# A change to a kernel

A Trainium2 kernel in Tile. Each change is traced through the code before it is run; then its result is given, and at the end why.

## The inputs

From the reference program:

~~~python
kernel_name = 'mk_hybrid_d2_jaxref_r8_e64ec9'
~~~

The reference program's inputs, by name, type and shape:

~~~text
L0_attn_a_hidden_states: float32 [4, 1024, 128]
L0_attn_a_Wq: float32 [128, 128]
L0_attn_a_Wf: float32 [128, 128]
L0_attn_a_Wi: float32 [128, 128]
L0_attn_a_Wo: float32 [128, 128]
L0_attn_b_Wq: float32 [128, 128]
L0_attn_b_Wk: float32 [128, 128]
L0_attn_b_Wv: float32 [128, 1024]
L0_attn_b_Wo: float32 [1024, 128]
L0_ffn_gate_weight: float32 [8, 128]
L0_ffn_ln_gamma: float32 [128]
L0_ffn_ln_beta: float32 [128]
L0_ffn_wi: float32 [8, 128, 512]
L0_ffn_wo: float32 [8, 512, 128]
L0_ffn_conf_w1: float32 [64, 128]
L0_ffn_conf_b1: float32 [64]
L0_ffn_conf_w2: float32 [1, 64]
L0_ffn_conf_b2: float32 [1]
L0_ffn_comp_w: float32 [1, 128]
L0_ffn_comp_b: float32 [1]
L1_attn_a_Wq: float32 [128, 128]
L1_attn_a_bq: float32 [128]
L1_attn_a_Wk: float32 [128, 128]
L1_attn_a_bk: float32 [128]
L1_attn_a_Wv: float32 [128, 128]
L1_attn_a_bv: float32 [128]
L1_attn_a_Wo: float32 [128, 128]
L1_attn_a_bo: float32 [128]
L1_attn_b_W_attn: float32 [128, 384]
L1_attn_b_b_attn: float32 [384]
L1_attn_b_W_proj: float32 [128, 128]
L1_attn_b_b_proj: float32 [128]
L1_attn_b_temperature: float32 [1]
L1_ffn_w1_w: float32 [512, 128]
L1_ffn_w1_s: float32 [512]
L1_ffn_w2_w: float32 [512, 128]
L1_ffn_w2_s: float32 [512]
L1_ffn_h1_w: float32 [512, 512]
L1_ffn_h1_s: float32 [512]
L1_ffn_h2_w: float32 [512, 512]
L1_ffn_h2_s: float32 [512]
L1_ffn_w3_w: float32 [128, 512]
L1_ffn_w3_s: float32 [128]
~~~

## The kernel

This version passes the check below. Parts that the changes do not touch are left out, as marked.

~~~python
# ... lines 1 to 5 stand in the diff
from concourse import mybir
from concourse._compat import with_exitstack
# ... lines 8 to 13 stand in the diff
P = 128
B, T = 4, 1024
NB = T // P
NT = B * NB
H = 16
DK = P // H
# ... lines 20 to 34 stand in the diff
        make_identity(nc, self.ident)
# ... lines 36 to 41 stand in the diff
        return self.ps2.tile([P, 1024], F32, tag="banks", name="banks")
    def evacuate(self, out, in_):
        self.turn += 1
        if self.turn % 2:
            self.nc.scalar.copy(out, in_)
        else:
            self.nc.vector.tensor_copy(out, in_)
    def transpose(self, dst, srcs):
        for i in range(0, len(srcs), 4):
            part = srcs[i : i + 4]
            ps = self.bank()
            for j, src in enumerate(part):
                self.nc.tensor.transpose(ps[:, j * P : (j + 1) * P], src, self.ident)
            n = len(part) * P
            self.evacuate(dst[:, i * P : i * P + n], ps[:, :n])
    def layernorm(self, pool, dst, src, n):
        nc = self.nc
        stats = pool.tile([P, n, 6], F32, tag="ln_stats", name="ln_stats")
# ... lines 60 to 67 left out
        nc.vector.reciprocal(r, r)
# ... lines 69 to 71 left out
        nc.vector.tensor_scalar(c, c, -0.5, 1.5, ALU.mult, ALU.add)
        nc.vector.tensor_mul(r, r, c)
        for t in range(n):
            nc.vector.tensor_scalar(
                dst[:, t, :], src[:, t, :], mv[:, t, 0:1], r[:, t : t + 1], ALU.subtract, ALU.mult
            )
    def normed(self, pool, b):
        xn = pool.tile([P, NB, P], F32, tag="xn", name="xn")
        self.layernorm(pool, xn, self.x[:, b * NB : (b + 1) * NB, :], NB)
        xnT = pool.tile([P, T], F32, tag="xnT", name="xnT")
        self.transpose(xnT, [xn[:, t, :] for t in range(NB)])
        return xnT
    def load(self, pool, name, ap, engine=None):
        t = pool.tile(list(ap.shape), F32, tag=name, name=name)
        (engine or self.nc.sync).dma_start(t, ap)
        return t
    def add_to_x(self, t, ps):
        self.nc.vector.tensor_add(self.x[:, t, :], self.x[:, t, :], ps)
def gated_linear_attention(k: Core, wqf_d, wi_d, wo_rep_d, x_d):
    nc, tc = k.nc, k.tc
    scale = DK ** (-0.5)
    with tc.tile_pool(name="gla_w", bufs=1) as wp, tc.tile_pool(name="gla", bufs=2) as pool:
        for b in range(B):
            nc.sync.dma_start(
                k.x[:, b * NB : (b + 1) * NB, :],
                x_d[b].rearrange("(t p) d -> p t d", p=P),
            )
            if b == 0:
                wqf = k.load(wp, "gla_wqf", wqf_d, nc.scalar)
                wi = k.load(wp, "gla_wi", wi_d, nc.scalar)
                wo_rep = k.load(wp, "gla_wo", wo_rep_d, nc.scalar)
        wi_rep = wp.tile([P, DK, P], F32, name="wi_rep")
        cols = wi.rearrange("p (h j) -> p h j", j=DK)
# ... lines 105 to 109 left out
        for b in range(B):
            xnT = k.normed(pool, b)
            sm = pool.tile([P, NB, 2, P], F32, tag="sm", name="sm")
            for t in range(0, NB, 2):
# ... lines 114 to 123 left out
                nmax = pool.tile([P, 4], F32, tag="nmax", name="nmax")
# ... lines 125 to 127 left out
                for g in range(4):
                    nc.scalar.activation(
                        e[:, g, :], logits[:, g, :], AF.Exp, bias=nmax[:, g : g + 1],
                        accum_out=ssum[:, g : g + 1],
# ... lines 132 to 136 left out
            qT = pool.tile([P, T], F32, tag="qT", name="qT")
# ... lines 138 to 140 left out
            kT = pool.tile([P, T], F32, tag="kT", name="kT")
# ... lines 142 to 169 left out
class Experts:
    def __init__(self, k: Core, pool, gateT_d, gamma_d, beta_d, wi_d, wo_d):
        nc = k.nc
        self.gateT = k.load(pool, "gateT", gateT_d)
        self.gamma = k.load(pool, "gamma", gamma_d.partition_broadcast(P))
        self.beta = k.load(pool, "beta", beta_d.partition_broadcast(P))
        self.wi = pool.tile([P, NE, NI], F32, name="moe_wi")
        self.wo = pool.tile([P, NE, NI // P, P], F32, name="moe_wo")
        for e in range(0, NE, 2):
            nc.sync.dma_start(self.wi[:, e : e + 2, :], wi_d[e : e + 2].rearrange("e p i -> p e i"))
            for j in (e, e + 1):
                nc.sync.dma_start(self.wo[:, j], wo_d[j].rearrange("(c p) h -> p c h", p=P))
        self.less = pool.tile([P, NE], F32, name="less")
        nc.gpsimd.iota(
            self.less, [[1, NE]], base=-NE, channel_multiplier=0, allow_small_or_imprecise_dtypes=True
        )
        self.spare = pool.tile([P, NT], F32, name="spare")
        nc.gpsimd.iota(
            self.spare, [[P, NT]], base=NSLOT, channel_multiplier=1, allow_small_or_imprecise_dtypes=True
        )
        self.before = pool.tile([P, P], F32, name="before")
        nc.gpsimd.affine_select(
            out=self.before, in_=k.ones, pattern=[[1, P]], compare_op=ALU.is_ge, fill=0.0,
            base=-1, channel_multiplier=-1,
        )
        self.carry = pool.tile([P, NE, NT], F32, name="carry")
        nc.gpsimd.memset(self.carry, 1.0)
        nc.gpsimd.memset(self.carry[:, :, 0:1], 0.0)
        self.zero = pool.tile([P, 4 * P], F32, name="zero")
        nc.gpsimd.memset(self.zero, 0.0)
def mixture_of_experts(k: Core, m: Experts, dram, name):
# ... lines 201 to 203 left out
    for i in range(4):
        rows = slots[i * 512 : (i + 1) * 512, :]
        nc.scalar.dma_start(rows.rearrange("(p a) f -> p (a f)", a=4), m.zero)
    with tc.tile_pool(name=f"moe_{name}", bufs=1) as pool, tc.tile_pool(name=f"moe2_{name}", bufs=2) as p2:
        tok = pool.tile([P, NT, P], F32, name="tok")
        lg_ps = k.bank()
        for b in range(B):
            cut = slice(b * NB, (b + 1) * NB)
# ... lines 212 to 223 left out
            for t in range(NB):
                at = (b * NB + t) * NE
# ... lines 226 to 229 left out
        shape = [P, NT, NE]
# ... lines 231 to 236 left out
        first = pool.tile(shape, F32, name="first")
# ... lines 238 to 250 left out
        before = k.bank()
        nc.tensor.matmul(before[:, : NT * NE], lhsT=m.before, rhs=flat, start=True, stop=True)
        count = k.bank()
# ... lines 254 to 269 left out
        nc.vector.tensor_scalar(keep, rank, float(CAP), None, ALU.is_lt)
        nc.vector.tensor_mul(weight, weight, keep)
        base = pool.tile([P, NT], F32, name="base")
        nc.vector.tensor_scalar(base, who, float(NE), float(CAP), ALU.add, ALU.mult)
        to = pool.tile([P, NT], F32, name="to")
        nc.vector.tensor_add(to, base, rank)
        nc.vector.tensor_sub(to, to, m.spare)
        nc.vector.tensor_mul(to, to, keep)
        nc.vector.tensor_add(to, to, m.spare)
        to_i = pool.tile([P, NT], I32, name="to_i")
        nc.vector.tensor_copy(to_i, to)
        nc.vector.tensor_mul(rank, rank, keep)
        nc.vector.tensor_add(base, base, rank)
        from_i = pool.tile([P, NT], I32, name="from_i")
        nc.vector.tensor_copy(from_i, base)
        for t in range(NT):
            nc.gpsimd.indirect_dma_start(
                out=slots,
                out_offset=bass.IndirectOffsetOnAxis(ap=to_i[:, t : t + 1], axis=0),
# ... lines 289 to 291 left out
        for e in range(NE):
            rows = slice(e * CAP, (e + 1) * CAP)
            given = p2.tile([P, CAP // P, P], F32, tag="given", name="given")
            nc.sync.dma_start(given, slots[rows, :].rearrange("(a p) f -> p a f", p=P))
            givenT = p2.tile([P, CAP], F32, tag="givenT", name="givenT")
            k.transpose(givenT, [given[:, a, :] for a in range(CAP // P)])
            hps = k.banks()
# ... lines 299 to 308 left out
            ops = k.bank()
            for a in range(CAP // P):
                for c in range(NI // P):
                    nc.tensor.matmul(
                        ops[:, a * P : (a + 1) * P],
                        lhsT=hid[:, c, a * P : (a + 1) * P],
                        rhs=m.wo[:, e, c, :],
                        start=(c == 0),
                        stop=(c == NI // P - 1),
                    )
            answer = p2.tile([P, CAP // P, P], F32, tag="answer", name="answer")
            nc.vector.tensor_copy(answer.rearrange("p a f -> p (a f)"), ops[:, :CAP])
            nc.scalar.dma_start(answers[rows, :].rearrange("(a p) f -> p a f", p=P), answer)
        for t in range(NT):
            got = p2.tile([P, P], F32, tag="got", name="got", bufs=4)
            nc.gpsimd.indirect_dma_start(
                out=got,
                out_offset=None,
                in_=answers,
                in_offset=bass.IndirectOffsetOnAxis(ap=from_i[:, t : t + 1], axis=0),
            )
# ... lines 330 to 488 stand in the diff
        wq = k.load(wp, "ra_wq", wq_d)
        wqs = k.load(wp, "ra_wqs", wqs_d)
        wkkv = k.load(wp, "ra_wkkv", wkkv_d)
        bq = k.load(wp, "ra_bq", bq_d)
        bqs = k.load(wp, "ra_bqs", bqs_d)
        bkkv = k.load(wp, "ra_bkkv", bkkv_d)
        wo = k.load(wp, "ra_wo", wo_d)
        bo = k.load(wp, "ra_bo", bo_d)
        cosT = k.load(wp, "ra_cosT", cosT_d, nc.scalar)
        sinT = k.load(wp, "ra_sinT", sinT_d, nc.scalar)
        cos = k.load(wp, "ra_cos", cos_d, nc.scalar)
        sin = k.load(wp, "ra_sin", sin_d, nc.scalar)
        block = k.load(wp, "ra_block", block_d, nc.scalar)
        for b in range(B):
            xnT = k.normed(pool, b)
            qT = pool.tile([P, T], F32, tag="qT", name="qT")
            for c in range(2):
                cut = slice(c * 512, (c + 1) * 512)
                ps = k.banks()
                for i, w in enumerate((wq, wqs)):
                    nc.tensor.matmul(
                        ps[:, i * 512 : (i + 1) * 512], lhsT=w, rhs=xnT[:, cut], start=True, stop=True
                    )
                other = pool.tile([P, 512], F32, tag="other", name="other")
                nc.vector.scalar_tensor_tensor(qT[:, cut], ps[:, :512], bq, cosT[:, cut], ALU.add, ALU.mult)
                nc.vector.scalar_tensor_tensor(other, ps[:, 512:], bqs, sinT[:, cut], ALU.add, ALU.mult)
                nc.gpsimd.tensor_add(qT[:, cut], qT[:, cut], other)
            kk = pool.tile([P, NB, P], F32, tag="kk", name="kk")
            ks = pool.tile([P, NB, P], F32, tag="ks", name="ks")
            v = pool.tile([P, NB, P], F32, tag="v", name="v")
            for t in range(NB):
                ps = k.bank()
                nc.tensor.matmul(
                    ps[:, : 3 * P], lhsT=xnT[:, t * P : (t + 1) * P], rhs=wkkv, start=True, stop=False
                )
                nc.tensor.matmul(ps[:, : 3 * P], lhsT=k.ones[0:1, :], rhs=bkkv, start=False, stop=True)
                nc.vector.tensor_mul(kk[:, t, :], ps[:, :P], cos[:, t, :])
                nc.vector.tensor_mul(ks[:, t, :], ps[:, P : 2 * P], sin[:, t, :])
                nc.scalar.copy(v[:, t, :], ps[:, 2 * P : 3 * P])
            nc.gpsimd.tensor_add(kk, kk, ks)
            ps = k.bank()
            for t in range(NB):
                nc.tensor.matmul(
                    ps[:, :P], lhsT=v[:, t, :], rhs=kk[:, t, :], start=(t == 0), stop=(t == NB - 1)
# ... lines 533 to 535 left out
            ps = k.bank()
            nc.tensor.matmul(ps[:, :P], lhsT=vk, rhs=wo, start=True, stop=True)
            kvo = pool.tile([P, P], F32, tag="kvo", name="kvo")
            k.evacuate(kvo, ps[:, :P])
            for t in range(NB):
                ps = k.bank()
                nc.tensor.matmul(
                    ps[:, :P], lhsT=qT[:, t * P : (t + 1) * P], rhs=kvo, start=True, stop=False
                )
                nc.tensor.matmul(ps[:, :P], lhsT=k.ones[0:1, :], rhs=bo, start=False, stop=True)
                k.add_to_x(b * NB + t, ps[:, :P])
class Dense:
    def __init__(self, k: Core, pool, w1_d, s1_d, w2_d, s2_d, h1_d, t1_d, h2_d, t2_d, w3_d, s3_d):
        nc = k.nc
        self.w1 = k.load(pool, "ff_w1", w1_d)
        self.w2 = k.load(pool, "ff_w2", w2_d)
        self.s1 = k.load(pool, "ff_s1", s1_d)
        self.s2 = k.load(pool, "ff_s2", s2_d)
        self.h1 = k.load(pool, "ff_h1", h1_d.rearrange("(c p) o -> p c o", p=P))
        self.t1 = k.load(pool, "ff_t1", t1_d)
        self.h2 = k.load(pool, "ff_h2", h2_d.rearrange("(c p) o -> p c o", p=P))
        self.t2 = k.load(pool, "ff_t2", t2_d)
        self.w3 = k.load(pool, "ff_w3", w3_d.rearrange("(c p) o -> p c o", p=P))
        s3 = k.load(pool, "ff_s3", s3_d.partition_broadcast(P))
        nc.vector.tensor_mul(self.w3, self.w3, s3.unsqueeze(1).to_broadcast([P, NH // P, P]))
def dense_layer(k: Core, f: Dense, name, out_d=None):
    nc, tc = k.nc, k.tc
    nc_h = NH // P
    with tc.tile_pool(name=f"ff_{name}", bufs=2) as pool:
        for b in range(B):
            xnT = k.normed(pool, b)
            for half in range(2):
                cols = xnT[:, half * 512 : (half + 1) * 512]
                h = pool.tile([P, nc_h, 512], F32, tag="h", name="h")
                for o in range(nc_h):
                    ps = k.banks()
                    for i, w in enumerate((f.w1, f.w2)):
                        nc.tensor.matmul(
                            ps[:, i * 512 : (i + 1) * 512], lhsT=w[:, o * P : (o + 1) * P], rhs=cols,
# ... lines 575 to 577 left out
                    nc.scalar.activation(gate, ps[:, :512], AF.Silu, scale=f.s1[:, o : o + 1])
                    nc.vector.scalar_tensor_tensor(
                        h[:, o, :], ps[:, 512:], f.s2[:, o : o + 1], gate, ALU.mult, ALU.mult
                    )
                for w, s in ((f.h1, f.t1), (f.h2, f.t2)):
                    nxt = pool.tile([P, nc_h, 512], F32, tag="h", name="h")
                    for o in range(nc_h):
                        ps = k.bank()
# ... lines 586 to 590 left out
                        nc.scalar.activation(nxt[:, o, :], ps, AF.Gelu, scale=s[:, o : o + 1])
                    h = nxt
                ps = k.bank()
                for t in range(4):
                    for c in range(nc_h):
                        nc.tensor.matmul(
                            ps[:, t * P : (t + 1) * P], lhsT=h[:, c, t * P : (t + 1) * P], rhs=f.w3[:, c, :],
                            start=(c == 0), stop=(c == nc_h - 1),
                        )
                at = b * NB + half * 4
                rows = k.x[:, at : at + 4, :]
                nc.vector.tensor_add(
                    rows.rearrange("p t d -> p (t d)"), rows.rearrange("p t d -> p (t d)"), ps
                )
                if out_d is not None:
                    nc.sync.dma_start(
                        out_d[b, half * 512 : (half + 1) * 512, :].rearrange("(t p) d -> p t d", p=P), rows
                    )
@with_exitstack
def kernel_body(ctx: ExitStack, tc: tile.TileContext, a: dict, out: bass.AP):
# ... lines 611 to 633 stand in the diff
    return v.reshape(-1, P).T
def _rotary_tables():
    freqs = (1.0 / np.float32(10000.0) ** np.arange(0, DK, 2, dtype=np.float32)).astype(np.float32)
    angles = np.arange(T, dtype=np.float32)[:, None] * freqs[None, :]
    cos = np.repeat(np.cos(angles), 2, axis=1)
    sin = np.repeat(np.sin(angles), 2, axis=1) * np.tile(np.float32([-1.0, 1.0]), DK // 2)
    return np.tile(cos, (1, H)).astype(np.float32), np.tile(sin, (1, H)).astype(np.float32)
def _layout(i):
    cos, sin = _rotary_tables()
    by_tile = lambda t: t.reshape(NB, P, P).transpose(1, 0, 2)
    block = np.kron(np.eye(H), np.ones((DK, DK))) / math.sqrt(DK)
# ... lines 645 to 650 stand in the diff
        "gla_wi": i["L0_attn_a_Wi"],
        "gla_wo": np.broadcast_to(wo, (H, DK, DK, P)).reshape(P, DK, P),
        "gateT": i["L0_ffn_gate_weight"].T,
        "gamma": i["L0_ffn_ln_gamma"],
        "beta": i["L0_ffn_ln_beta"],
        "moe_wi": i["L0_ffn_wi"],
        "moe_wo": i["L0_ffn_wo"],
        "ca_wq": i["L0_attn_b_Wq"],
        "ca_wk": i["L0_attn_b_Wk"],
        "ca_wv": i["L0_attn_b_Wv"],
        "ca_wo": i["L0_attn_b_Wo"],
        "ra_wq": ra["Wq"],
        "ra_bq": ra["bq"][:, None],
        "ra_wqs": _swapped(ra["Wq"]),
        "ra_bqs": _swapped(ra["bq"])[:, None],
        "ra_wkkv": np.concatenate([ra["Wk"], _swapped(ra["Wk"]), ra["Wv"]], axis=1),
        "ra_bkkv": np.concatenate([ra["bk"], _swapped(ra["bk"]), ra["bv"]])[None, :],
        "ra_wo": ra["Wo"],
        "ra_bo": ra["bo"][None, :],
        "ra_cosT": cos.T,
        "ra_sinT": sin.T,
        "ra_cos": by_tile(cos),
        "ra_sin": by_tile(sin),
        "ra_block": block.astype(np.float32),
        "aa_wq": wa[:, :P],
        "aa_wk": wa[:, P : 2 * P],
        "aa_wv": wa[:, 2 * P :],
        "aa_bq": ba[:P, None],
        "aa_bk": ba[P : 2 * P, None],
        "aa_bv": ba[None, 2 * P :],
# ... lines 681 to 686 stand in the diff
        "ff_s2": _columns(i["L1_ffn_w2_s"]),
        "ff_h1": i["L1_ffn_h1_w"].T,
        "ff_t1": _columns(i["L1_ffn_h1_s"]),
        "ff_h2": i["L1_ffn_h2_w"].T,
        "ff_t2": _columns(i["L1_ffn_h2_s"]),
        "ff_w3": i["L1_ffn_w3_w"].T,
        "ff_s3": i["L1_ffn_w3_s"],
    }
    return {n: np.ascontiguousarray(v) for n, v in a.items()}
def kernel(**inputs):
    import concourse.bacc as bacc
    from concourse.bass_utils import run_bass_kernel_spmd
    laid = _layout({n: np.asarray(v) for n, v in inputs.items()})
    nc = bacc.Bacc("TRN2", target_bir_lowering=False, num_devices=1)
    arrays, args = {}, {}
    for name, v in laid.items():
        arrays[f"in_{name}_dram"] = v
        args[name] = nc.dram_tensor(
            f"in_{name}_dram", v.shape, mybir.dt.from_np(v.dtype), kind="ExternalInput"
        ).ap()
    out = nc.dram_tensor("out_0_dram", (B, T, P), F32, kind="ExternalOutput").ap()
# ... lines 708 to 711 left out
~~~

## The check

Each version is built for the chip and then run in the instruction-level simulator with its race detector on. The run must end, and the outputs must be finite and agree with the reference within bounds. A version can fail by a data race, a semaphore race, a deadlock, NaN or inf, wrong values, a read of memory that it has not written, or a refusal by the build. The simulator fills memory that was never written with NaN and refuses most reads of bytes that still belong to an earlier tile. Tile gives a tile its slot at its first write; tiles of one tag take their slots in the order in which the code first writes them, while other ready work may be reordered; a deadlock over slots is found when the kernel is built.

## Change 1, to the kernel above

~~~diff
--- before.py
+++ after.py
@@ -1,5 +1,5 @@
 import math
-from contextlib import ExitStack
+from contextlib import ExitStack, contextmanager
 import numpy as np
 import concourse.bass as bass
 import concourse.tile as tile
@@ -8,6 +8,8 @@
 from concourse.masks import make_identity
 F32 = mybir.dt.float32
 I32 = mybir.dt.int32
+F32R = mybir.dt.float32r
+BF16 = mybir.dt.bfloat16
 AF = mybir.ActivationFunctionType
 ALU = mybir.AluOpType
 AX = mybir.AxisListType
@@ -20,15 +22,13 @@
 NE, CAP, NI = 8, 256, 512
 NSLOT = NE * CAP
 NH = 512
+NEAR = 2 * NB + 4
 EPS = 1e-5
 BIG = 1e30
 class Core:
     def __init__(self, ctx: ExitStack, tc: tile.TileContext):
         self.tc, self.nc = tc, tc.nc
         nc = tc.nc
-        psum = bass.MemoryType.PSUM
-        self.ps2 = ctx.enter_context(tc.tile_pool(name="ps2", bufs=2, space=psum))
-        self.ps1 = ctx.enter_context(tc.tile_pool(name="ps1", bufs=4, space=psum))
         self.const = ctx.enter_context(tc.tile_pool(name="const", bufs=1))
         self.x = self.const.tile([P, NT, P], F32, name="x")
         self.ident = self.const.tile([P, P], F32, name="ident")
@@ -36,6 +36,14 @@
         self.ones = self.const.tile([P, P], F32, name="ones")
         nc.gpsimd.memset(self.ones, 1.0)
         self.turn = 0
+    @contextmanager
+    def psum(self, name, singles, doubles):
+        space = bass.MemoryType.PSUM
+        with (
+            self.tc.tile_pool(name=f"{name}_ps1", bufs=singles, space=space) as self.ps1,
+            self.tc.tile_pool(name=f"{name}_ps2", bufs=doubles, space=space) as self.ps2,
+        ):
+            yield
     def bank(self):
         return self.ps1.tile([P, 512], F32, tag="bank", name="bank")
     def banks(self):
@@ -330,159 +338,370 @@
             nc.vector.scalar_tensor_tensor(
                 x[:, t, :], got, weight[:, t : t + 1], x[:, t, :], ALU.mult, ALU.add
             )
-def softmax_attention(
-    k: Core, name, dv, wq, wk, wv, wo, scale, mask, slopes=None, bq=None, bk=None, bv=None, bo=None
-):
+class Pairs:
+    def __init__(self, k: Core, pool, dram, name, held, near):
+        nc = k.nc
+        self.k, self.name, self.at, self.held = k, name, near, held
+        self.rows = near + 4 * DK
+        self.q = [pool.tile([P, T], F32R, name=f"{name}_q{i}") for i in range(held)]
+        self.k_ = [pool.tile([P, T], F32R, name=f"{name}_k{i}") for i in range(held)]
+        for t in self.q:
+            nc.gpsimd.memset(t.bitcast(F32), 0.0)
+        for t in self.k_:
+            nc.vector.memset(t.bitcast(F32), 1.0)
+        self.images = [
+            [dram.tile([H, DK, 4, T], F32, name=f"{name}_{s}{i}") for s in "qk"] for i in range(2)
+        ]
+    def lay_out(self, b, which, hi, lo):
+        rows = self.images[b % 2][which].rearrange("h d a t -> (h d) a t")
+        for a in range(4):
+            part = (lo if a >= 2 else hi) if which == 0 else (lo if a % 2 else hi)
+            self.k.nc.sync.dma_start(rows[:, a, :], part.bitcast(F32))
+    def load(self, n):
+        b, p = divmod(n, H // 2)
+        for which, tiles in ((0, self.q), (1, self.k_)):
+            for g in range(2):
+                at = 64 * g + self.at
+                self.k.nc.sync.dma_start(
+                    tiles[n % self.held].bitcast(F32)[at : at + 4 * DK, :],
+                    self.images[b % 2][which][2 * p + g].rearrange("d a t -> (d a) t"),
+                )
+    def product(self, out, n, g, queries, keys, stationary, last, stop=True):
+        rows = slice(64 * g, 64 * g + self.rows + 2 * last)
+        q = self.q[n % self.held][rows, queries]
+        kk = self.k_[n % self.held][rows, keys]
+        lhsT, rhs = (q, kk) if stationary == "q" else (kk, q)
+        self.k.nc.tensor.matmul(out, lhsT=lhsT, rhs=rhs, start=True, stop=stop, skip_group_check=True)
+    def maxima(self, n, pool, mask, steps):
+        k, nc = self.k, self.k.nc
+        nm = pool.tile([P, 2, 2, NB], F32, tag="nm", name="nm", bufs=3)
+        for i, c in steps:
+            cols = min(512, (i + 1) * P - 512 * c)
+            for g in range(2):
+                ps = k.bank()
+                own = i < 4 * (c + 1)
+                self.product(
+                    ps[:, :cols], n, g, slice(i * P, (i + 1) * P), slice(512 * c, 512 * c + cols),
+                    "q", False, not (own and callable(mask)),
+                )
+                to = nm[:, c, g, i : i + 1]
+                if own and not callable(mask):
+                    junk = pool.tile([P, 512], F32, tag="junk", name="junk")
+                    nc.vector.tensor_tensor_reduce(
+                        junk[:, :cols], ps[:, :cols], mask[:, 512 - cols :], -1.0, 3e38, ALU.add, ALU.min, to
+                    )
+                    continue
+                if own:
+                    mask(ps[:, cols - P : cols], g)
+                nc.vector.tensor_reduce(to, ps[:, :cols], AX.X, ALU.max, negate=True)
+            yield
+        nc.vector.tensor_tensor(nm[:, 0, :, 4:], nm[:, 0, :, 4:], nm[:, 1, :, 4:], ALU.min)
+        ps = k.bank()
+        nc.tensor.transpose(ps[:16, :P], nm[:, 0].rearrange("p g i -> p (g i)"), k.ident)
+        hi = pool.tile([16, P], F32R, tag="nm_hi", name="nm_hi")
+        nc.scalar.copy(hi, ps[:16, :P])
+        lo = pool.tile([16, P], F32R, tag="nm_lo", name="nm_lo")
+        nc.vector.tensor_sub(lo, ps[:16, :P], hi.bitcast(F32))
+        for g in range(2):
+            for r, part in enumerate((hi, lo)):
+                at = 64 * g + self.rows + r
+                nc.sync.dma_start(
+                    self.q[n % self.held].bitcast(F32)[at : at + 1, :].rearrange("o (i c) -> o i c", c=P),
+                    part.bitcast(F32)[g * NB : (g + 1) * NB, :],
+                )
+BY_QUERY = [(i, c) for i in range(NB) for c in range(i // 4 + 1)]
+BY_KEY = [(c, j) for c in range(2) for j in range(4 * c + 4)]
+def softmax_attention(k: Core, pairs: Pairs, pool, work, ps_e, scale, mask, prologue, group, consume):
+    nc = k.nc
+    per = H // 2
+    count = B * per
+    def all_maxima():
+        for n in range(count):
+            yield from pairs.maxima(n, pool, mask, BY_QUERY)
+    ahead = all_maxima()
+    def step():
+        next(ahead, None)
+    prologue(0)
+    for n in range(4):
+        pairs.load(n)
+    for _ in range(len(BY_QUERY) * 3 // 2 * group):
+        step()
+    late = None
+    for first in range(0, count, group):
+        if first % per == 2:
+            if first // per + 1 < B:
+                prologue(first // per + 1)
+        for n in range(first + 4, first + 4 + group):
+            if n < count:
+                pairs.load(n)
+        for c, j in BY_KEY:
+            start = max(j * P, c * 512)
+            w = (c + 1) * 512 - start
+            es = []
+            for n in range(first, first + group):
+                ps = ps_e.tile([P, 2, 512], F32, tag="scores", name="scores")
+                for g in range(2):
+                    pairs.product(
+                        ps[:, g, :w], n, g, slice(start, start + w), slice(j * P, (j + 1) * P), "k", True
+                    )
+                e = work.tile([P, 2, 512], F32, tag="e", name="e")
+                nc.scalar.activation(e[:, :, :w], ps[:, :, :w], AF.Exp, scale=scale)
+                if j >= 4 * c:
+                    nc.gpsimd.affine_select(
+                        out=e[:, :, :P], in_=e[:, :, :P], pattern=[[0, 2], [1, P]],
+                        compare_op=ALU.is_ge, fill=0.0, base=0, channel_multiplier=-1,
+                    )
+                es.append(e)
+                step()
+            if late is not None:
+                consume(*late)
+            late = (first, c, j, es)
+    consume(*late)
+    step()
+def add_projection(k: Core, pool, first, count, ctxt, wo, bo=None):
+    nc = k.nc
+    n = ctxt.shape[2] // P
+    for i in range(count):
+        cT = pool.tile([P, n * P], F32, tag="cT", name="cT")
+        k.transpose(cT, [ctxt[:, i, c * P : (c + 1) * P] for c in range(n)])
+        ps = k.bank()
+        for c in range(n):
+            nc.tensor.matmul(
+                ps[:, :P], lhsT=cT[:, c * P : (c + 1) * P], rhs=wo[:, c, :],
+                start=(c == 0), stop=(c == n - 1 and bo is None),
+            )
+        if bo is not None:
+            nc.tensor.matmul(ps[:, :P], lhsT=k.ones[0:1, :], rhs=bo, start=False, stop=True)
+        k.add_to_x(first + i, ps[:, :P])
+def causal_attention(k: Core, dram, wq_d, wk_d, wv_d, wo_d):
     nc, tc = k.nc, k.tc
-    nchunk = H * dv // P
-    width = 256 if dv * H > P else P
-    held = width // dv
-    per = 512 // width
+    dv = 64
+    space = bass.MemoryType.PSUM
     with (
-        tc.tile_pool(name=f"{name}_b", bufs=1) as one,
-        tc.tile_pool(name=f"{name}_s", bufs=2) as two,
-        tc.tile_pool(name=f"{name}_w", bufs=3) as work,
+        tc.tile_pool(name="ca", bufs=1) as one,
+        tc.tile_pool(name="ca_s", bufs=2) as two,
+        tc.tile_pool(name="ca_e", bufs=4) as work,
+        k.psum("ca", 2, 2),
+        tc.tile_pool(name="ca_pse", bufs=1, space=space) as ps_e,
     ):
-        own = one.tile([P, H], F32, name="own")
+        wq = k.load(one, "ca_wq", wq_d)
+        wk = k.load(one, "ca_wk", wk_d)
+        wv = k.load(one, "ca_wv", wv_d)
+        wo = k.load(one, "ca_wo", wo_d.rearrange("(c p) n -> p c n", p=P))
+        mask = one.tile([P, 512], F32, name="mask")
+        nc.gpsimd.memset(mask, 0.0)
         nc.gpsimd.affine_select(
-            out=own, in_=k.ones[:, :H], pattern=[[-DK, H]], compare_op=ALU.is_ge, fill=0.0,
-            base=0, channel_multiplier=1,
+            out=mask, in_=mask, pattern=[[-1, 512]], compare_op=ALU.is_ge, fill=-BIG,
+            base=512 - P, channel_multiplier=1,
         )
-        nc.gpsimd.affine_select(
-            out=own, in_=own, pattern=[[DK, H]], compare_op=ALU.is_ge, fill=0.0,
-            base=DK - 1, channel_multiplier=-1,
-        )
-        for b in range(B):
+        pairs = Pairs(k, one, dram, "ca", 5, 1)
+        vs = [one.tile([P, NB, 4, dv + 1], F32, name=f"v{i}") for i in range(2)]
+        for v in vs:
+            nc.gpsimd.memset(v[:, :, :, dv : dv + 1], 1.0)
+        normal = {}
+        def prologue(b):
             xnT = k.normed(two, b)
-            qT = two.tile([P, T], F32, tag="qT", name="qT")
-            kT = two.tile([P, T], F32, tag="kT", name="kT")
-            for dst, w, bias, by in ((qT, wq, bq, scale), (kT, wk, bk, None)):
+            normal[b] = xnT
+            for which, w in enumerate((wq, wk)):
+                hi = two.tile([P, T], F32R, tag="hi", name="hi")
+                lo = two.tile([P, T], F32R, tag="lo", name="lo")
                 for c in range(2):
                     cut = slice(c * 512, (c + 1) * 512)
                     ps = k.bank()
                     nc.tensor.matmul(ps, lhsT=w, rhs=xnT[:, cut], start=True, stop=True)
-                    if bias is not None and by is not None:
-                        nc.vector.tensor_scalar(dst[:, cut], ps, bias, by, ALU.add, ALU.mult)
-                    elif bias is not None:
-                        nc.vector.tensor_scalar(dst[:, cut], ps, bias, None, ALU.add)
-                    elif by is not None:
-                        nc.vector.tensor_scalar(dst[:, cut], ps, by, None, ALU.mult)
-                    else:
-                        k.evacuate(dst[:, cut], ps)
-            ctxt = one.tile([P, NB, H * dv], F32, tag="ctx", name="ctx")
-            for h in range(H):
-                if h % held == 0:
-                    v = two.tile([P, NB, width], F32, tag="v", name="v")
-                    for t in range(0, NB, per):
-                        ps = k.bank()
-                        for i in range(per):
-                            out = ps[:, i * width : (i + 1) * width]
-                            nc.tensor.matmul(
-                                out,
-                                lhsT=xnT[:, (t + i) * P : (t + i + 1) * P],
-                                rhs=wv[:, h * dv : h * dv + width],
-                                start=True,
-                                stop=(bv is None),
-                            )
-                            if bv is not None:
-                                nc.tensor.matmul(out, lhsT=k.ones[0:1, :], rhs=bv, start=False, stop=True)
-                        k.evacuate(v[:, t : t + per, :].rearrange("p t c -> p (t c)"), ps)
-                q = two.tile([P, T], F32, tag="q", name="q")
-                nc.gpsimd.tensor_scalar(q, qT, own[:, h : h + 1], None, ALU.mult)
-                add = mask
-                if slopes is not None:
-                    add = two.tile([P, T], F32, tag="table", name="table")
-                    nc.gpsimd.tensor_scalar(add, mask, slopes[h], None, ALU.mult)
-                sums = two.tile([P, NB], F32, tag="sums", name="sums")
-                av = k.bank()
-                for i in range(NB):
-                    nk = (i + 1) * P
-                    sc = k.banks()
-                    for c in range(0, nk, 512):
-                        end = min(c + 512, nk)
-                        nc.tensor.matmul(
-                            sc[:, c:end], lhsT=q[:, i * P : nk], rhs=kT[:, c:end], start=True, stop=True
-                        )
-                    neg = work.tile([P, T], F32, tag="neg", name="neg")
-                    nmax = work.tile([P, 1], F32, tag="nmax", name="nmax")
-                    nc.vector.tensor_tensor_reduce(
-                        neg[:, :nk], sc[:, :nk], add[:, T - nk :], -1.0, 3e38, ALU.add, ALU.min, nmax
-                    )
-                    e = work.tile([P, T], F32, tag="e", name="e")
-                    nc.scalar.activation(
-                        e[:, :nk], neg[:, :nk], AF.Exp, bias=nmax, scale=-1.0,
-                        accum_out=sums[:, i : i + 1],
-                    )
-                    eT = work.tile([P, T], F32, tag="eT", name="eT")
-                    k.transpose(eT, [e[:, c * P : (c + 1) * P] for c in range(i + 1)])
-                    at = h % held * dv
-                    for c in range(i + 1):
-                        nc.tensor.matmul(
-                            av[:, i * dv : (i + 1) * dv],
-                            lhsT=eT[:, c * P : (c + 1) * P],
-                            rhs=v[:, c, at : at + dv],
-                            start=(c == 0),
-                            stop=(c == i),
-                        )
-                nc.vector.reciprocal(sums, sums)
-                nc.vector.tensor_mul(
-                    ctxt[:, :, h * dv : (h + 1) * dv],
-                    av[:, : NB * dv].rearrange("p (t d) -> p t d", d=dv),
-                    sums.unsqueeze(2).to_broadcast([P, NB, dv]),
-                )
-            for i in range(NB):
-                cT = work.tile([P, nchunk * P], F32, tag="cT", name="cT")
-                k.transpose(cT, [ctxt[:, i, c * P : (c + 1) * P] for c in range(nchunk)])
+                    nc.scalar.copy(hi[:, cut], ps)
+                    nc.vector.tensor_sub(lo[:, cut], ps, hi[:, cut].bitcast(F32))
+                pairs.lay_out(b, which, hi, lo)
+            if b == 0:
+                values(b, 0)
+        def values(b, r):
+            v = vs[r % 2]
+            for t in range(0, NB, 2):
                 ps = k.bank()
-                for c in range(nchunk):
+                for i in range(2):
                     nc.tensor.matmul(
-                        ps[:, :P], lhsT=cT[:, c * P : (c + 1) * P], rhs=wo[:, c, :],
-                        start=(c == 0), stop=(c == nchunk - 1 and bo is None),
-                    )
-                if bo is not None:
-                    nc.tensor.matmul(ps[:, :P], lhsT=k.ones[0:1, :], rhs=bo, start=False, stop=True)
-                k.add_to_x(b * NB + i, ps[:, :P])
-def causal_attention(k: Core, wq_d, wk_d, wv_d, wo_d):
+                        ps[:, i * 256 : (i + 1) * 256],
+                        lhsT=normal[b][:, (t + i) * P : (t + i + 1) * P],
+                        rhs=wv[:, r * 256 : (r + 1) * 256],
+                        start=True, stop=True,
+                    )
+                nc.scalar.copy(
+                    v[:, t : t + 2, :, :dv], ps.rearrange("p (t h d) -> p t h d", t=2, d=dv)
+                )
+        held = {}
+        def consume(n, c, j, es):
+            b, p = divmod(n, H // 2)
+            if c == 0 and j == 0:
+                if p % 4 == 0:
+                    held["ctx"] = one.tile([P, NB, 8, dv], F32, tag="ctx", name="ctx")
+                if p % 2 == 1:
+                    nb, nr = divmod(b * 4 + p // 2 + 1, 4)
+                    if nb < B:
+                        values(nb, nr)
+            if j == 0:
+                held["av"] = k.banks().rearrange("p (g c) -> p g c", g=2)
+            av, e = held["av"], es[0]
+            v = vs[p // 2 % 2]
+            for g in range(2):
+                low = max(j, 4 * c)
+                for i in range(low, 4 * c + 4):
+                    at = (i - 4 * c) * (dv + 1)
+                    nc.tensor.matmul(
+                        av[:, g, at : at + dv + 1],
+                        lhsT=e[:, g, (i - low) * P : (i - low + 1) * P],
+                        rhs=v[:, j, (2 * p + g) % 4, :],
+                        start=(j == 0 and i == 4 * c), stop=(j == i), skip_group_check=True,
+                    )
+            if j == 4 * c + 3:
+                got = av[:, :, : 4 * (dv + 1)].rearrange("p g (i d) -> p g i d", d=dv + 1)
+                sums = two.tile([P, 2, 4], F32, tag="sums", name="sums")
+                nc.vector.reciprocal(sums, got[:, :, :, dv])
+                h = 2 * p % 8
+                for g in range(2):
+                    nc.vector.tensor_mul(
+                        held["ctx"][:, 4 * c : 4 * c + 4, h + g, :],
+                        got[:, g, :, :dv],
+                        sums[:, g].unsqueeze(2).to_broadcast([P, 4, dv]),
+                    )
+                if c == 1 and p % 4 == 3:
+                    part = held["ctx"].rearrange("p t h d -> p t (h d)")
+                    add_projection(k, two, b * NB, NB, part, wo[:, p // 4 * 4 : p // 4 * 4 + 4, :])
+        softmax_attention(
+            k, pairs, two, work, ps_e, 1.0 / math.sqrt(DK), mask, prologue, 1, consume
+        )
+def alibi_attention(
+    k: Core, dram, wq_d, wk_d, wv_d, bq_d, bk_d, bv_d, wo_d, bo_d, temp_d, qrows_d, krows_d
+):
     nc, tc = k.nc, k.tc
-    with tc.tile_pool(name="ca", bufs=1) as wp:
-        wq = k.load(wp, "ca_wq", wq_d)
-        wk = k.load(wp, "ca_wk", wk_d)
-        wv = k.load(wp, "ca_wv", wv_d)
-        wo = k.load(wp, "ca_wo", wo_d.rearrange("(c p) n -> p c n", p=P))
-        mask = wp.tile([P, T], F32, name="mask")
-        nc.gpsimd.memset(mask, 0.0)
-        nc.gpsimd.affine_select(
-            out=mask, in_=mask, pattern=[[-1, T]], compare_op=ALU.is_ge, fill=-BIG,
-            base=T - P, channel_multiplier=1,
-        )
-        softmax_attention(k, "ca", 64, wq, wk, wv, wo, 1.0 / math.sqrt(DK), mask)
-def alibi_attention(k: Core, wq_d, wk_d, wv_d, bq_d, bk_d, bv_d, wo_d, bo_d, temp_d):
-    nc, tc = k.nc, k.tc
-    start = 2.0 ** (-(2.0 ** (-(math.log2(H) - 3))))
-    slopes = [float(np.float32(start * start**i)) for i in range(H)]
-    with tc.tile_pool(name="aa", bufs=1) as wp:
-        wq = k.load(wp, "aa_wq", wq_d)
-        wk = k.load(wp, "aa_wk", wk_d)
-        wv = k.load(wp, "aa_wv", wv_d)
-        bq = k.load(wp, "aa_bq", bq_d)
-        bk = k.load(wp, "aa_bk", bk_d)
-        bv = k.load(wp, "aa_bv", bv_d)
-        wo = k.load(wp, "aa_wo", wo_d.rearrange("(c p) n -> p c n", p=P))
-        bo = k.load(wp, "aa_bo", bo_d)
-        scale = k.load(wp, "aa_scale", temp_d.partition_broadcast(P))
+    space = bass.MemoryType.PSUM
+    with (
+        tc.tile_pool(name="aa", bufs=1) as one,
+        tc.tile_pool(name="aa_s", bufs=2) as two,
+        tc.tile_pool(name="aa_e", bufs=4) as work,
+        k.psum("aa", 3, 1),
+        tc.tile_pool(name="aa_pse", bufs=2, space=space) as ps_e,
+        tc.tile_pool(name="aa_pso", bufs=1, space=space) as ps_o,
+    ):
+        pairs = Pairs(k, one, dram, "aa", H // 2, NEAR)
+        wq = k.load(one, "aa_wq", wq_d)
+        wk = k.load(one, "aa_wk", wk_d)
+        wv = k.load(one, "aa_wv", wv_d)
+        bq = k.load(one, "aa_bq", bq_d)
+        bk = k.load(one, "aa_bk", bk_d)
+        bv = k.load(one, "aa_bv", bv_d)
+        wo = k.load(one, "aa_wo", wo_d.rearrange("(c p) n -> p c n", p=P))
+        bo = k.load(one, "aa_bo", bo_d)
+        scale = k.load(one, "aa_scale", temp_d.partition_broadcast(P))
         nc.vector.reciprocal(scale, scale)
         nc.vector.tensor_scalar_mul(scale, scale, 1.0 / math.sqrt(DK))
-        mask = wp.tile([P, T], F32, name="rel")
-        nc.gpsimd.iota(
-            mask, [[1, T]], base=P - T, channel_multiplier=-1, allow_small_or_imprecise_dtypes=True
+        krows = two.tile([P, T], F32, tag="xn", name="krows")
+        nc.scalar.dma_start(krows[:NEAR, :], krows_d)
+        krows_r = two.tile([P, T], F32R, tag="hi", name="krows_r")
+        nc.gpsimd.tensor_copy(krows_r[:NEAR, :], krows[:NEAR, :])
+        for h in range(H):
+            at = 64 * (h % 2)
+            nc.scalar.dma_start(
+                pairs.k_[h // 2].bitcast(F32)[at : at + NEAR, :], krows_r.bitcast(F32)[:NEAR, :]
+            )
+        for h in range(0, H, 4):
+            qrows = two.tile([P, T], F32, tag="xn", name="qrows")
+            nc.scalar.dma_start(qrows[: 4 * NEAR, :], qrows_d[h : h + 4].rearrange("h r t -> (h r) t"))
+            qrows_r = two.tile([P, T], F32R, tag="hi", name="qrows_r")
+            nc.gpsimd.tensor_copy(qrows_r[: 4 * NEAR, :], qrows[: 4 * NEAR, :])
+            for i in range(4):
+                at = 64 * (i % 2)
+                nc.scalar.dma_start(
+                    pairs.q[(h + i) // 2].bitcast(F32)[at : at + NEAR, :],
+                    qrows_r.bitcast(F32)[i * NEAR : (i + 1) * NEAR, :],
+                )
+        full = one.tile([P, 2, P], F32, name="full")
+        nc.gpsimd.memset(full[:, 1, :], 0.0)
+        nc.gpsimd.tensor_copy(full[:, 0, :], k.ident)
+        nc.gpsimd.affine_select(
+            out=full[:, 1, :], in_=full[:, 1, :], pattern=[[-1, P]], compare_op=ALU.is_ge, fill=-BIG,
+            base=0, channel_multiplier=1,
         )
-        nc.gpsimd.affine_select(
-            out=mask, in_=mask, pattern=[[-1, T]], compare_op=ALU.is_ge, fill=-BIG,
-            base=T - P, channel_multiplier=1,
-        )
-        softmax_attention(
-            k, "aa", DK, wq, wk, wv, wo, scale, mask, slopes, bq, bk, bv, bo
-        )
+        low = one.tile([P, 2, P], BF16, name="low")
+        nc.gpsimd.tensor_copy(low, full)
+        halves = one.tile([P, 2, 2, P], BF16, name="halves")
+        for g in range(2):
+            for a in range(2):
+                nc.scalar.dma_start(halves[64 * g : 64 * g + 64, a, :, :], low[64 * a : 64 * a + 64, :, :])
+        def mask(ps, g):
+            for a in range(2):
+                part = halves[64 * g : 64 * g + 64, a]
+                nc.tensor.matmul(
+                    ps, lhsT=part[:, 0, :], rhs=part[:, 1, :], start=False, stop=(a == 1),
+                    skip_group_check=True,
+                )
+        vs = [one.tile([P, NB, H, 32], F32, name=f"v{i}") for i in range(2)]
+        for v in vs:
+            nc.gpsimd.memset(v, 0.0)
+            nc.gpsimd.memset(v[:, :, :, DK : DK + 1], 1.0)
+        def prologue(b):
+            xnT = k.normed(two, b)
+            for which, (w, bias) in enumerate(((wq, bq), (wk, bk))):
+                hi = two.tile([P, T], F32R, tag="hi", name="hi")
+                lo = two.tile([P, T], F32R, tag="lo", name="lo")
+                for c in range(2):
+                    cut = slice(c * 512, (c + 1) * 512)
+                    ps = k.bank()
+                    nc.tensor.matmul(ps, lhsT=w, rhs=xnT[:, cut], start=True, stop=True)
+                    val = two.tile([P, 512], F32, tag="val", name="val", bufs=1)
+                    if which == 0:
+                        nc.vector.tensor_scalar(val, ps, bias, scale, ALU.add, ALU.mult)
+                    else:
+                        nc.vector.tensor_scalar(val, ps, bias, None, ALU.add)
+                    nc.scalar.copy(hi[:, cut], val)
+                    nc.gpsimd.tensor_sub(lo[:, cut], val, hi[:, cut].bitcast(F32))
+                pairs.lay_out(b, which, hi, lo)
+            v = vs[b % 2]
+            for t in range(0, NB, 4):
+                ps = k.bank()
+                for i in range(4):
+                    out = ps[:, i * P : (i + 1) * P]
+                    nc.tensor.matmul(
+                        out, lhsT=xnT[:, (t + i) * P : (t + i + 1) * P], rhs=wv, start=True, stop=False
+                    )
+                    nc.tensor.matmul(out, lhsT=k.ones[0:1, :], rhs=bv, start=False, stop=True)
+                nc.scalar.copy(
+                    v[:, t : t + 4, :, :DK], ps.rearrange("p (t h d) -> p t h d", t=4, d=DK)
+                )
+        held = {}
+        def consume(n, c, j, es):
+            b, p = divmod(n, H // 2)
+            r = p // 2
+            if c == 0 and j == 0 and p == 0:
+                held["ctx"] = two.tile([P, NB, H, DK], F32, tag="ctx", name="ctx")
+            if j == 0:
+                held["o"] = ps_o.tile([P, 512], F32, tag="o", name="o")
+            o, ctxt, v = held["o"], held["ctx"], vs[b % 2]
+            skip = max(j - 4 * c, 0) * P
+            for i in range(4):
+                nc.tensor.matmul(
+                    o[32 * i : 32 * i + 32, skip:],
+                    lhsT=v[:, j, 4 * r + i, :],
+                    rhs=es[i // 2][:, i % 2, : 512 - skip],
+                    start=(j == 0), stop=(j == 4 * c + 3), skip_group_check=True,
+                )
+            if j == 4 * c + 3:
+                o_sb = two.tile([P, 512], F32, tag="o_sb", name="o_sb", bufs=1)
+                nc.scalar.copy(o_sb, o)
+                ps = k.bank()
+                for i in range(4):
+                    nc.tensor.transpose(ps[:, i * P : (i + 1) * P], o_sb[:, i * P : (i + 1) * P], k.ident)
+                got = ps.rearrange("p (t h d) -> p t h d", t=4, d=32)
+                sums = two.tile([P, 4, 4], F32, tag="sums", name="sums")
+                nc.vector.reciprocal(sums, got[:, :, :, DK])
+                nc.vector.tensor_mul(
+                    ctxt[:, 4 * c : 4 * c + 4, 4 * r : 4 * r + 4, :],
+                    got[:, :, :, :DK],
+                    sums.unsqueeze(3).to_broadcast([P, 4, 4, DK]),
+                )
+                if r == 3:
+                    part = ctxt.rearrange("p t h d -> p t (h d)")[:, 4 * c : 4 * c + 4, :]
+                    add_projection(k, two, b * NB + 4 * c, 4, part, wo, bo)
+        softmax_attention(k, pairs, two, work, ps_e, 1.0, mask, prologue, 2, consume)
 def rotary_attention(k: Core, wq_d, bq_d, wqs_d, bqs_d, wkkv_d, bkkv_d, wo_d, bo_d, cosT_d, sinT_d, cos_d, sin_d, block_d):
     nc, tc = k.nc, k.tc
     with tc.tile_pool(name="ra", bufs=1) as wp, tc.tile_pool(name="ra_s", bufs=2) as pool:
@@ -611,23 +830,47 @@
     k = Core(ctx, tc)
     dram = ctx.enter_context(tc.tile_pool(name="dram", bufs=1, space=bass.MemoryType.DRAM))
     with tc.tile_pool(name="moe_w", bufs=1) as wp:
-        gated_linear_attention(k, a["gla_wqf"], a["gla_wi"], a["gla_wo"], a["x"])
-        m = Experts(k, wp, a["gateT"], a["gamma"], a["beta"], a["moe_wi"], a["moe_wo"])
-        mixture_of_experts(k, m, dram, "0")
-        causal_attention(k, a["ca_wq"], a["ca_wk"], a["ca_wv"], a["ca_wo"])
-        mixture_of_experts(k, m, dram, "1")
+        with k.psum("first", 4, 2):
+            gated_linear_attention(k, a["gla_wqf"], a["gla_wi"], a["gla_wo"], a["x"])
+            m = Experts(k, wp, a["gateT"], a["gamma"], a["beta"], a["moe_wi"], a["moe_wo"])
+            mixture_of_experts(k, m, dram, "0")
+        causal_attention(k, dram, a["ca_wq"], a["ca_wk"], a["ca_wv"], a["ca_wo"])
+        with k.psum("second", 4, 2):
+            mixture_of_experts(k, m, dram, "1")
     with tc.tile_pool(name="ff_w", bufs=1) as wp:
         f = Dense(k, wp, *(a[n] for n in _DENSE))
-        rotary_attention(k, *(a[n] for n in _ROTARY))
-        dense_layer(k, f, "0")
-        alibi_attention(k, *(a[n] for n in _ALIBI))
-        dense_layer(k, f, "1", out)
+        with k.psum("third", 4, 2):
+            rotary_attention(k, *(a[n] for n in _ROTARY))
+            dense_layer(k, f, "0")
+        alibi_attention(k, dram, *(a[n] for n in _ALIBI))
+        with k.psum("fourth", 4, 2):
+            dense_layer(k, f, "1", out)
 _DENSE = ["ff_w1", "ff_s1", "ff_w2", "ff_s2", "ff_h1", "ff_t1", "ff_h2", "ff_t2", "ff_w3", "ff_s3"]
 _ROTARY = [
     "ra_wq", "ra_bq", "ra_wqs", "ra_bqs", "ra_wkkv", "ra_bkkv", "ra_wo", "ra_bo",
     "ra_cosT", "ra_sinT", "ra_cos", "ra_sin", "ra_block",
 ]
-_ALIBI = ["aa_wq", "aa_wk", "aa_wv", "aa_bq", "aa_bk", "aa_bv", "aa_wo", "aa_bo", "aa_temp"]
+_ALIBI = [
+    "aa_wq", "aa_wk", "aa_wv", "aa_bq", "aa_bk", "aa_bv", "aa_wo", "aa_bo", "aa_temp", "aa_qrows", "aa_krows",
+]
+def _split(v):
+    v = np.asarray(v, np.float32)
+    hi = ((v.view(np.uint32) + np.uint32(0x800)) & np.uint32(0xFFFFF000)).view(np.float32)
+    return hi, (v - hi).astype(np.float32)
+def _alibi_rows():
+    start = 2.0 ** (-(2.0 ** (-(math.log2(H) - 3))))
+    slopes = np.float32([start * start**i for i in range(H)])
+    tile_of, place = np.divmod(np.arange(T), P)
+    q = np.zeros((H, NEAR, T), np.float32)
+    kk = np.zeros((NEAR, T), np.float32)
+    steps = P * (np.arange(NB)[:, None] - tile_of[None, :])
+    q[:, :NB], q[:, NB : 2 * NB] = _split(slopes[:, None, None] * steps.astype(np.float32))
+    kk[:NB] = kk[NB : 2 * NB] = tile_of[None, :] == np.arange(NB)[:, None]
+    q[:, 2 * NB], q[:, 2 * NB + 1] = (s[:, None] for s in _split(slopes))
+    kk[2 * NB : 2 * NB + 2] = place
+    q[:, 2 * NB + 2], q[:, 2 * NB + 3] = _split(-slopes[:, None] * place.astype(np.float32))
+    kk[2 * NB + 2 :] = 1.0
+    return q, kk
 def _swapped(w):
     return w.reshape(*w.shape[:-1], -1, 2)[..., ::-1].reshape(w.shape)
 def _columns(v):
@@ -645,6 +888,7 @@
     wa, ba = i["L1_attn_b_W_attn"], i["L1_attn_b_b_attn"]
     ra = {n: i[f"L1_attn_a_{n}"] for n in ("Wq", "bq", "Wk", "bk", "Wv", "bv", "Wo", "bo")}
     wo = i["L0_attn_a_Wo"].reshape(H, 1, DK, P)
+    qrows, krows = _alibi_rows()
     a = {
         "x": i["L0_attn_a_hidden_states"],
         "gla_wqf": np.concatenate([i["L0_attn_a_Wq"], i["L0_attn_a_Wf"]], axis=1),
@@ -681,6 +925,8 @@
         "aa_wo": i["L1_attn_b_W_proj"],
         "aa_bo": i["L1_attn_b_b_proj"][None, :],
         "aa_temp": i["L1_attn_b_temperature"],
+        "aa_qrows": qrows,
+        "aa_krows": krows,
         "ff_w1": i["L1_ffn_w1_w"].T,
         "ff_s1": _columns(i["L1_ffn_w1_s"]),
         "ff_w2": i["L1_ffn_w2_w"].T,
~~~

### Trace

1. The hunks, in order.
 - Imports and constants: `F32R`, `BF16`, `NEAR = 2 * NB + 4` = 20.
 - `Core`: the fixed PSUM pools become `psum(name, singles, doubles)`, opened per phase.
 - `Pairs`: F32R q/k tiles, DRAM images, loads, `product`, and `maxima` as a generator.
 - `softmax_attention`: a pipelined loop over head pairs with key-major scores.
 - `causal_attention` and `alibi_attention`: new pools, `prologue`, `values` and `consume`.
 - `tile_hybrid_kernel`, `_split`, `_alibi_rows`, `_layout`: wiring and two new inputs.

2. PSUM, at 2 KiB per bank. Causal: 2 singles, 2 doubles (4 banks), and `ps_e` with one [P,2,512] tile (2 banks), 8 in all. ALiBi: 3 singles, `ps_e` bufs=2 (4), `ps_o` 1, which is 8. Its doubles pool would add 2, but no ALiBi path calls `k.banks()`, so no tile of that tag exists. The other phases use 4 + 4. All fit if an empty pool costs nothing.

3. SBUF in the ALiBi phase is tight, so bytes per partition.
 - const: 16384 + 512 + 512 = 17408.
 - ff_w: 4096 + 16384 + 2048 + 512 + 128 = 23168.
 - `one`: 16 q/k tiles 65536, four weights 2048, biases and scale 1120, full/low/halves 2560, vs 32768, giving 104032.
 - `two`, doubled: xn, xnT, hi, lo 16384; ctx 4096; nm_hi and nm_lo 1024; cT 512; nm, sums and layernorm scraps about 512. That is 22528, twice 45056. `val` and `o_sb` with bufs=1 add 4096.
 - `work`: 16384.
 The total is about 210144 against about 208 KiB. It fits, with under 3 KiB spare. The causal phase comes to about 196 KiB.

4. Partition ranges. DK = 8, so `4 * DK` = 32. Causal `rows` = 33, with two max rows 35; g=1 spans 64 to 98. ALiBi `rows` = 52, then 54; g=1 spans 64 to 117. Loads land at 64g+near, max rows at 64g+rows, near rows at 64g. They do not overlap. Causal row 0 holds q=0 and k=1, adding nothing. The k rows under the maxima stay 1.0 from the memset.

5. Are the hi/lo products complete? q uses (hi, hi, lo, lo) and k uses (hi, lo, hi, lo) over a = 0..3. Both images flatten `(d a)` alike, so all four cross products are summed.

6. Can a score product run before its maximum is loaded? `BY_QUERY` has 4·1 + 4·2 = 12 entries, `BY_KEY` 4 + 8 = 12. Causal: 18 initial steps; the tail of n=0 runs on call 13. Trip first=0 makes calls 19 to 30, and n=1's tail is call 25, before first=1. A middle trip f begins with 18+12f calls made, and n=f's tail is call 12f+13. ALiBi: 36 calls first, tails of n=0 and 1 at 13 and 25; first=0 makes 37 to 60, covering the tails of n=2 and 3. At the end `next(ahead, None)` absorbs the surplus. This closes.

7. Are loads early enough, and do they overwrite live tiles? Causal trip f loads n=f+4 into tile (f+4)%5, that of pair f-1, whose products are already written in code order. ALiBi has 8 tiles; first=0 loads 4 and 5. `prologue(b+1)` at first%8=2 precedes the load of the next batch's first pair at first%8=4. Image b%2 is rewritten only at the prologue of b+2. Tile orders those accesses.

8. Live tiles. Causal `e` needs late 1 plus current 1 of 4 slots; ALiBi needs 2+2 = 4 of 4, and `consume(*late)` frees two before the next two are written. `nm` needs few of its 3. Causal `vs`: at p=1 repetition 1 goes to vs[1]; at p=3 repetition 2 goes to vs[0], last read at p=1; at p=7 the next batch's repetition 0 goes to vs[0], last read at p=5. `ctx` has one slot, projected at p%4==3 before the next first write. No slot cycle appears.

9. PSUM accumulation. Causal `av` starts only on `j == 0 and i == 4 * c`; other column groups find cleared bits and overwrite. That is an idiom the Trainium skill's PSUM page gives for groups sharing a bank. In ALiBi the four outputs at `o[32 * i : 32 * i + 32, skip:]` lie in different quadrants, and j=0, the start, has skip=0, writing all columns. Row tiles g=0 and g=1 write separate banks (`ps[:, g, :w]`) or separate `bank` tiles.

10. Maxima masks. For i=5, c=1, cols = 256 and causal `mask[:, 256:]` has its diagonal in the last 128 columns. In ALiBi the two 64-row identity halves add -1e30 above the diagonal, into a group left open by `stop` False. Unwritten `nm[:, 1, :, :4]` is never read. The maximum therefore covers past keys only.

11. The max DMA has destination [1, 8, 128] and source [8, 128], 1024 elements each. Whether the builder accepts differing ranks is not shown; no fault is charged. Likewise F32R is filled through `bitcast(F32)`, which avoids a casting DMA.

12. Is the masked part of the score finite? `nc.scalar.activation(e[:, :, :w], ps[:, :, :w], AF.Exp, scale=scale)` runs on the unmasked scores; only afterwards does `affine_select` write 0 into the diagonal block. The exponent for future keys is score minus a maximum that excluded them. In causal this is a plain dot-product difference over sqrt(8), modest for layernormed inputs unless the weights are large.

13. In ALiBi the rows add a bias. `steps` is P·(key tile − query tile), plus `slopes`·key place, minus `slopes`·query place: slope·(key − query), positive for future keys. For H=16, start = 2^(-(2^-1)) = 0.7071, the slope of head 0. In a diagonal block with query place 0 and key place 127 the bias is 0.7071·127 = 89.80. Key 126 gives 89.10, as does query place 1 with key 127. The softmax scale is already in q, so `scale` is 1.0.

14. The float32 limit is exp(88.72) = 3.4e38. At query place 0 the subtracted maximum is at least that query's own score, with bias 0. The exponent is 89.80 plus (score of key 127 minus that maximum). It stays below 88.72 only if that difference is under about -1.08. There are 4 batches × 8 diagonal blocks with three such positions each for head 0, so some overflow is very likely unless attention scores are unusually spread downward. The activation tables page of the Trainium skill says inputs past the high threshold take a saturation cubic; it does not clamp exp to a finite value here. `e` then holds inf.

15. Does the later select rescue it? It replaces the bad positions by 0.0 before any `consume` matmul reads `e`, so outputs would be right and finite. The inf nonetheless is the result of an instruction, an infinity on the way. The replaced code added -BIG before its exponential, so it had no such value.

16. Weighing. Slots, indices, accumulation and order close. The tight space fits. The one fault is the ALiBi Exp over future keys of head 0 in diagonal blocks: slope 0.7071 times 127 passes the float32 exponent limit. It depends on data and not on schedule. What remains open is whether a masked intermediate inf is refused; a pass is possible if only outputs are examined. The forecast is inf on the way.

Verdict before the run: it produces NaN or inf (chance of passing: 40 in 100).

### Result

The version produced NaN or inf.

~~~text
NonfiniteError: dt.float32@scores_14964_set:[[1024, 128], [1, 1024]]_acted has 3 nonfinite elements, 0.002288818359375%
~~~

## Trying a fix

Step 14 found it: its three head-0 positions match the 3 nonfinite elements among 128 × 1024 of an acted `scores` tile, which is `[P, 2, 512]` read at full width `w`. The diagonal blocks need a bound before `AF.Exp`, in the loop both attentions share.

~~~diff
--- before.py
+++ after.py
@@ -445,4 +445,6 @@
                         ps[:, g, :w], n, g, slice(start, start + w), slice(j * P, (j + 1) * P), "k", True
                     )
+                    if j >= 4 * c:
+                        nc.vector.tensor_scalar(ps[:, g, :P], ps[:, g, :P], 80.0, None, ALU.min)
                 e = work.tile([P, 2, 512], F32, tag="e", name="e")
                 nc.scalar.activation(e[:, :, :w], ps[:, :, :w], AF.Exp, scale=scale)
~~~

Future keys occur only in the first P columns when `j >= 4 * c`; capped at 80, their exponentials stay finite until the select writes 0. Past keys lie near or below zero after the maximum, so the cap leaves them alone. Each new instruction writes float32 within one bank after a closed group, and takes no new space. Later ALiBi arithmetic or the final comparison could still show a hidden fault. Chance of passing: 80 in 100.

The patched version passed the check.

The pass confirms that bounding the diagonal blocks before Exp removes the nonfinite values. The loop is shared, so it does not show whether causal attention had any; the patched version was not run on a chip. The patch cures the fault: no future key's exponent can overflow, and the select still writes 0. By the code the outputs do not depend on the cap, since the select overwrites every element that the cap can change; what the patch removes is the infinity on the way. It gives up the direct step from product to Exp, adding a VectorE pass per diagonal block and `g`. Masking in PSUM before Exp, as `maxima` does in ALiBi, would be another place, with the mask turned to keys by queries.

## Why change 1 failed

The deciding rule comes from the message: an activation result must be finite, even where a later instruction overwrites it.

Before the change, `tensor_tensor_reduce` added the mask's `-BIG` to future keys ahead of `AF.Exp`, so their exponentials were 0.

On a chip the select would replace those elements by 0.0 before any `consume` matmul reads `e`, so by the code only the checker objects. What the chip's Exp returns there is not run.

The trace in hindsight. Steps 12 to 15 decided it, and by the right cause. The message does not name the phase; ALiBi head 0 is likely, by the count.

One statement goes too far. Step 14 says of the saturation cubic that "it does not clamp exp to a finite value here". The Trainium skill's page "ScalarE: Activation LUTs" gives +Inf→+Inf for exp, which settles nothing for a finite input past the threshold, so that was a guess about the chip; the simulator's message supplies the nonfinite result.

The result settles step 16's doubt: a masked intermediate inf is refused when it is an activation's result. It also shows that the build accepted the empty doubles pool of step 2 and the DMA of step 11. The patched version's pass shows that the slots, accumulation and order weighed in step 16 hold in this check.

To carry over. When a causal mask moves from before an exponential to after it, bound the exponent of the masked positions, including any bias growing toward future keys, against float32's 88.72; a later select does not hide an inf from this check.
